# A change to a kernel

A Trainium2 kernel in raw Bass. Each change is traced through the code before it is run; then its result is given, and at the end why.

## The inputs

From the reference program:

~~~python
kernel_name = 'mk_cond_resid_d2_seqx_r4_a6ac93'
_drawn_inputs = setup_inputs
def setup_inputs(seed: int=0):
    np.random.seed(seed)
    _w = jnp.asarray
    def _rec_inputs():
        import jax
        import jax.numpy as jnp
        _rk = jax.random.key(seed)
        x = -0.000125 + 0.9999 * jax.random.normal(jax.random.fold_in(_rk, 1), (2, 1024, 256), jnp.float32)
        _lenS = 1024 - jax.random.randint(jax.random.fold_in(_rk, 7), (2,), 0, max(1, 1024 // 4) + 1, jnp.int32)
        _lenS2 = 1024 - jax.random.randint(jax.random.fold_in(_rk, 8), (2,), 0, max(1, 1024 // 4) + 1, jnp.int32)
        cond_1024 = 0.00513981 + 1.0024 * jax.random.normal(jax.random.fold_in(_rk, 11), (2, 256), jnp.float32)
        return (x, cond_1024)
    x, cond_1024 = _rec_inputs()
    def _L0_cond_setup():
        import jax, jax.numpy as jnp
        import numpy as np
        IN_FEATURES = 256
        OUT_FEATURES = 256
        BATCH = 32
        SEQ = 256
        EPS = 1e-08
        key = jax.random.key(seed)
        k1, k2, k3 = jax.random.split(key, 3)
        Efou = jax.random.normal(k1, (BATCH, SEQ, IN_FEATURES), dtype=jnp.float32)
        y = jax.random.normal(k2, (BATCH, IN_FEATURES), dtype=jnp.float32)
        weight = jax.random.normal(k3, (IN_FEATURES, OUT_FEATURES), dtype=jnp.float32)
        return {'Efou': Efou, 'y': y, 'weight': weight}
    _L0_cond_all = _L0_cond_setup()
    _L0_cond_in = {k: v for k, v in _L0_cond_all.items() if k in ('weight',)}
    del _L0_cond_all
    def _L1_cond_setup():
        import jax, jax.numpy as jnp
        import numpy as np
        import math
        N, T, D, H = (64, 128, 256, 256)
        key = jax.random.key(seed)
        k1, k2, k3, k4 = jax.random.split(key, 4)
        x = jax.random.normal(k1, (N, T, D), dtype=jnp.float32)
        h0 = jax.random.normal(k2, (N, H), dtype=jnp.float32)
        Wx = jax.random.normal(k3, (D, 4 * H), dtype=jnp.float32) / math.sqrt(D)
        Wh = jax.random.normal(k4, (H, 4 * H), dtype=jnp.float32) / math.sqrt(H)
        b = jnp.zeros((4 * H,), dtype=jnp.float32)
        return {'x': x, 'h0': h0, 'Wx': Wx, 'Wh': Wh, 'b': b}
    _L1_cond_all = _L1_cond_setup()
    _L1_cond_in = {k: v for k, v in _L1_cond_all.items() if k in ('Wx', 'Wh', 'b')}
    del _L1_cond_all
    return {'x': x, 'cond_1024': cond_1024, 'L0_cond_weight': _L0_cond_in['weight'], 'L1_cond_Wx': _L1_cond_in['Wx'], 'L1_cond_Wh': _L1_cond_in['Wh'], 'L1_cond_b': _L1_cond_in['b']}
def setup_inputs(seed=0):
    import zlib
    import numpy as np
    out = dict(_drawn_inputs(seed))
    spreads = {'L1_cond_b': (0.0, 0.355)}
    factors = {}
    for name, (base, spread) in spreads.items():
        noise = np.random.default_rng([zlib.crc32(name.encode()), seed]).standard_normal(out[name].shape)
        drawn = base * np.exp(spread * noise) if base else spread * noise
        out[name] = jnp.asarray(drawn.astype(out[name].dtype))
    for name, factor in factors.items():
        out[name] = (out[name] * factor).astype(out[name].dtype)
    return out
~~~

## The kernel

This version passes the check below. Lines that stand in the diff are not repeated here, as marked.

~~~python
from contextlib import ExitStack
import concourse.bass as bass
from concourse import mybir
F32 = mybir.dt.float32
F16 = mybir.dt.float16
BF16 = mybir.dt.bfloat16
U32 = mybir.dt.uint32
ALU = mybir.AluOpType
ACT = mybir.ActivationFunctionType
AX = mybir.AxisListType
P = 128
BANK = 512
UNROLL = 8
# ... lines 14 to 24 stand in the diff
    K = D // P
    M = wx.shape[1] // P
    G = M // K
# ... lines 28 to 33 stand in the diff
    with ExitStack() as ctx:
        def sb(name, shape, dt=F32):
            return ctx.enter_context(nc.sbuf_tensor(name, shape, dt))
        def sem(name):
            return ctx.enter_context(nc.semaphore(name))
        x_rows = sb("x_rows", [P, B * NT, D])
        w_sb = sb("w_sb", [P, K, D])
        wx_sb = sb("wx_sb", [P, K, G * D])
        wh_sb = sb("wh_sb", [P, K, G * D])
        small_rows = sb("small_rows", [NSMALL, P])
        ident = sb("ident", [P, P])
        ident_b = sb("ident_b", [P, P], BF16)
        ones_row = sb("ones_row", [1, P])
        small = sb("small", [P, NSMALL])
        ys = sb("ys", [P, B, K])
        ys2 = sb("ys2", [P, B, K])
        w2 = sb("w2", [P, K, D])
        wy = sb("wy", [P, B, K, D])
        var = sb("var", [P, CB])
        root = sb("root", [P, CB])
# ... lines 54 to 68 stand in the diff
        rest = sb("rest", [P, M * B, HALF])
        hring = sb("hring", [P, UNROLL, CB])
        sig_f = sb("sig_f", [P, CB])
        scan_in = sb("scan_in", [P, 6 * CB + 2 + 2])
        scan_a = scan_in[:, 0:3 * CB].rearrange("p (c s) -> p c s", s=3)
        scan_b = scan_in[:, 3 * CB + 2:6 * CB + 2].rearrange("p (c s) -> p c s", s=3)
        sig_ig = scan_in[:, 2:6 * CB + 2].rearrange("p (h c s) -> p h c s", h=2, s=3)[:, :, :, 0]
        scan_h = sb("scan_h", [P, CB, 3])
        h_parts = sb("h_parts", [P, 2, CB, 3], F16)
        y_cols = sb("y_cols", [P, B, UNROLL, K])
        y_rows = sb("y_rows", [P, QUAD])
        psum = ctx.enter_context(nc.psum_tensor("psum", [P, 8, BANK], F32))
        banks = [psum[:, i, :] for i in range(8)]
        sums = slice(2 * CB, 3 * CB)
        pre_f = banks[F_BANK][:, sums]
        pre_o = banks[O_BANK][:, 2 * CB:2 * CB + B]
        pre_g = banks[G_BANK][:, sums]
        pre_ig = psum[:, I_BANK:G_BANK + 1, sums]
        cell = banks[CELL][:, 0:3 * CB].rearrange("p (c s) -> p c s", s=3)
        s_x = [[sem(f"s_x{b}_{n}") for n in range(NB)] for b in range(B)]
        s_w, s_wx, s_wh, s_small = sem("s_w"), sem("s_wx"), sem("s_wh"), sem("s_small")
        s_zero, s_ident, s_identb, s_ones = sem("s_zero"), sem("s_ident"), sem("s_identb"), sem("s_ones")
        s_filled = sem("s_filled")
        s_act, s_dve = sem("s_act"), sem("s_dve")
        s_ys2, s_w2, s_wy = sem("s_ys2"), sem("s_w2"), sem("s_wy")
        s_wh2, s_wx2 = sem("s_wh2"), sem("s_wx2")
        s_wmax, s_scales = sem("s_wmax"), sem("s_scales")
# ... lines 96 to 101 stand in the diff
        hring_saved, pool_seen, store_seen = sem("hring_saved"), sem("pool_seen"), sem("store_seen")
        h_hi, h_lo, h_all = sem("h_hi"), sem("h_lo"), sem("h_all")
        f_mm, g_mm = sem("f_mm"), sem("g_mm")
        o0_mm, o_mm = sem("o0_mm"), sem("o_mm")
        f_sum, o0_sum = sem("f_sum"), sem("o0_sum")
        ig_in = sem("ig_in")
        f_act, o0_act, o_act = sem("f_act"), sem("o0_act"), sem("o_act")
        cell_in, c_done, t_done = sem("cell_in"), sem("c_done"), sem("t_done")
# ... lines 110 to 122 stand in the diff
        def read_out(g):
            who = groups[g][1]
            return (s_act if who == "act" else s_dve), sum(1 for _, e in groups[:g + 1] if e == who)
        def last_read(kind, n=None):
            found = {}
            for g, (what, who) in enumerate(groups):
                if what[0] == kind and (n is None or what[3] == n):
                    found[who] = read_out(g)
            return list(found.values())
        block = ctx.enter_context(nc.Block())
        @block.sync
# ... lines 134 to 145 stand in the diff
            sp.sem_inc(s_out, 2 * 16 * stores)
            with sp.Fori(0, NI) as i:
                sp.wait_ge(y_turned, i + 2)
                sp.sem_inc(store_seen, 1)
                for q in range(stores):
                    sp.dma_start(out_t[q, :, bass.ds(i * (UNROLL * K), UNROLL * K), :],
                                 y_rows[q * QUAD:(q + 1) * QUAD, :]).then_inc(s_out, 16)
            sp.wait_ge(s_out, 16 * stores * (NI + 2))
        @block.gpsimd
        def _(pool):
            nc.gpsimd.memset(ident[:, :], 0.0).then_inc(s_zero, 1)
            nc.gpsimd.memset(ones_row[:, :], 1.0).then_inc(s_ones, 1)
            pool.wait_ge(s_zero, 1)
            nc.gpsimd.affine_select(out=ident[:, :], in_=ident[:, :], compare_op=ALU.not_equal, fill=1.0,
# ... lines 160 to 166 stand in the diff
                return ap.rearrange("p (g c) s -> p g c s", g=G)
# ... lines 168 to 175 stand in the diff
                nc.gpsimd.tensor_tensor(res, src, parts(half, 0), ALU.subtract).then_inc(s_pool, 1)
                settle()
                nc.gpsimd.tensor_copy(parts(half, 1), res).then_inc(s_pool, 1)
                settle()
                nc.gpsimd.tensor_tensor(parts(half, 2), res, parts(half, 1), ALU.subtract).then_inc(ring_full, 1)
            def save(half, t0):
                columns = y_cols[:, :, half * HALF:(half + 1) * HALF, :].rearrange("p b s k -> p k b s")
                now = xt[:, :, :, bass.ds(t0, HALF)]
                nc.gpsimd.tensor_tensor(columns, now, hring[:, half * HALF:(half + 1) * HALF, :].rearrange("p s (k b) -> p k b s", b=B),
                                        ALU.add).then_inc(hring_saved, 1)
# ... lines 186 to 207 stand in the diff
                        pool.wait_ge(y_turned, i + 1)
                        pool.sem_inc(pool_seen, 1)
                    save(half, t + half * HALF)
            for half in range(2):
                pool.wait_ge(h_all, T - UNROLL + (half + 1) * HALF)
                if half == 0:
                    pool.wait_ge(y_turned, NI)
                save(half, T - UNROLL + half * HALF)
        @block.tensor
        def _(pe):
            def start_group(what):
                g = order[what]
                if g >= 8:
                    pe.wait_ge(*read_out(g - 8))
                return banks[g % 8]
            def mm(out_, lhs, rhs, first, last):
                return nc.tensor.matmul(out_, lhs, rhs, start=first, stop=last, skip_group_check=True)
            pe.wait_ge(s_ident, 1)
            pe.wait_ge(s_small, 32)
            nc.tensor.transpose(start_group(("small",))[:, 0:NSMALL], small_rows[:, :],
                                ident[0:NSMALL, 0:NSMALL]).then_inc(s_filled, 1)
            bank = start_group(("var",))
            pe.wait_ge(s_ys2, 1)
            pe.wait_ge(s_w2, 1)
            for m in range(K):
                for k in range(K):
                    last = mm(bank[:, m * B:(m + 1) * B], w2[:, k, m * P:(m + 1) * P], ys2[:, :, k], m == 0 and k == 0, k == K - 1)
            last.then_inc(s_filled, 1)
            def transpose_x(n):
                for b in range(B):
                    pe.wait_ge(s_x[b][n], 16)
                    for k in range(K):
                        bank = start_group(("xt", b, k, n))
                        for j in range(BANK // P):
# ... lines 242 to 256 stand in the diff
            h0 = small[:, 0:B * K].rearrange("p (b k) -> p b k", k=K)
            for m in range(M):
# ... lines 259 to 293 stand in the diff
                start = 2 * CB if bank == I_BANK else 0
                return banks[bank][:, start + B * first:start + B * last].rearrange("p (c b) -> p c b", b=B)
            def in_ring(gate, u, part, first, last):
                return ring[:, u, gate, part, B * first:B * last].rearrange("p (c b) -> p c b", b=B)
            def input_apart(gate, u, first, last):
                columns = apart(gate, first, last)
                mm(columns.rearrange("p c q b -> p q c b"), ident_b[:, :],
                   ring[:, u, gate, 0:2, B * first:B * last].rearrange("p q (c b) -> p q c b", b=B), True, True)
                return mm(columns[:, :, 0, :], ident_b[:, :], in_ring(gate, u, 2, first, last), False, True)
            def input_together(gate, bank, u, first, last):
                for part in range(3):
                    mm_ = mm(together(bank, first, last), ident_b[:, :], in_ring(gate, u, part, first, last), part == 0, True)
                return mm_
            def products(gate, bank, h_part, first, last):
                for c in range(first, last):
                    m = gate * K + c
                    for k in range(K):
                        for w_part in range(2):
                            mm_ = mm(together(bank, c, c + 1)[:, 0, :], wh_p[:, w_part, k, m * P:(m + 1) * P],
                                     h_parts[:, h_part, k * B:(k + 1) * B, 2], False, True)
                return mm_
            def products_apart(gate, first, last):
                for c in range(first, last):
                    m = gate * K + c
                    for k in range(K):
                        for w_part in range(2):
                            mm_ = mm(apart(gate, c, c + 1)[:, 0, :, :], wh_p[:, w_part, k, m * P:(m + 1) * P],
                                     h_parts[:, :, k * B:(k + 1) * B, 2], False, True)
                return mm_
            for gate_mm in (f_mm, g_mm, o0_mm, o_mm):
# ... lines 324 to 334 stand in the diff
                    input_apart(GATE_O, u, 0, 1)
# ... lines 336 to 341 stand in the diff
                    products_apart(GATE_F, 0, K).then_inc(f_mm, 1)
                    products_apart(GATE_G, 0, K).then_inc(g_mm, 1)
                    products(GATE_I, I_BANK, 1, 0, K).then_inc(ig_in, 1)
                    products_apart(GATE_O, 0, 1).then_inc(o0_mm, 1)
                    products(GATE_O, O_REST, 0, 1, K)
                    products(GATE_O, O_REST, 1, 1, K).then_inc(o_mm, 1)
        @block.vector
        def _(dve):
            chain = [0]
            def link(ins):
                chain[0] += 1
                ins.then_inc(s_chain, 1)
                dve.wait_ge(s_chain, chain[0])
            def group(what):
                dve.wait_ge(s_filled, order[what] + 1)
                return bank_of(what)
            dve.wait_ge(*read_out(order[("small",)]))
            link(nc.vector.tensor_scalar(ys[:, :, :], small[:, 0:B * K].rearrange("p (b k) -> p b k", k=K),
                                         1.0 / float(D) ** 0.5, None, ALU.mult))
# ... lines 361 to 372 stand in the diff
            bank = group(("var",))
            nc.vector.tensor_scalar(var[:, :], bank[:, 0:CB], EPS, None, ALU.add).then_inc(s_dve, 1)
            def read_x(n):
# ... lines 376 to 416 stand in the diff
            link(nc.vector.memset(scan_h[:, :, :], 0.0))
# ... lines 418 to 435 stand in the diff
            nc.vector.memset(cell, 0.0).then_inc(c_done, 1)
            def parts_of(gate, chunks):
                return banks[BANK_OF_GATE[gate]][:, 0:2 * B * chunks].rearrange("p (c q b) -> p c b q", b=B, q=2)
            def by_chunk(ap):
                return ap.rearrange("p (c b) -> p c b", b=B)
            def flat(ap):
                return ap.rearrange("p c s -> p (c s)")
            columns = y_cols[:, :, :, :].rearrange("p b s k -> p (b s k)")
            dve.sem_inc(f_sum, 1)
            dve.sem_inc(o0_sum, 1)
            with dve.Fori(0, NI) as i:
                t = i * UNROLL
                for u in range(UNROLL):
                    step = dve.snap(t + u + 2)
                    both = dve.snap((t + u + 1) * 2)
                    dve.wait_ge(f_mm, step)
                    nc.vector.tensor_reduce(by_chunk(pre_f), parts_of(GATE_F, K), AX.X, ALU.add).then_inc(f_sum, 1)
                    dve.wait_ge(g_mm, step)
                    nc.vector.tensor_reduce(by_chunk(pre_g), parts_of(GATE_G, K), AX.X, ALU.add).then_inc(ig_in, 1)
                    dve.wait_ge(f_act, step)
                    nc.vector.tensor_tensor(scan_b[:, :, 2], sig_f[:, :], cell[:, :, 2], ALU.mult).then_inc(cell_in, 1)
                    dve.wait_ge(o0_mm, step)
                    nc.vector.tensor_reduce(by_chunk(pre_o), parts_of(GATE_O, 1), AX.X, ALU.add).then_inc(o0_sum, 1)
                    dve.wait_ge(cell_in, both)
                    nc.vector.tensor_tensor_scan(flat(cell), flat(scan_a), flat(scan_b),
                                                 0.0, ALU.mult, ALU.add).then_inc(c_done, 1)
                    dve.wait_ge(t_done, step)
                    nc.vector.scalar_tensor_tensor(out=h_parts[:, 0, :, 2], in0=scan_h[:, :, 1], scalar=2.0 ** H_SCALE,
                                                   in1=scan_h[:, :, 2], op0=ALU.mult, op1=ALU.mult).then_inc(h_hi, 1)
                    dve.wait_ge(h_hi, step)
                    nc.vector.tensor_tensor_scan(flat(h_parts[:, 1, :, :]), flat(scan_h[:, :, :]), flat(h_parts[:, 0, :, :]),
                                                 0.0, ALU.mult, ALU.subtract).then_inc(h_lo, 1)
                    if u % HALF == 0:
                        dve.wait_ge(hring_saved, 2 * i + u // HALF + 1)
                    nc.vector.tensor_tensor(hring[:, u, :], scan_h[:, :, 1], scan_h[:, :, 2], ALU.mult).then_inc(h_all, 1)
                    if u == HALF:
                        dve.wait_ge(s_out, (i + 1) * (16 * (P // QUAD)))
                        nc.vector.transpose(y_rows[:, :], columns).then_inc(y_turned, 1)
            dve.wait_ge(hring_saved, 2 + 2 * NI)
            dve.wait_ge(s_out, 16 * (P // QUAD) * (NI + 1))
            nc.vector.transpose(y_rows[:, :], columns).then_inc(y_turned, 1)
        @block.scalar
        def _(act):
            act.dma_start(w_sb[:, :, :], w.rearrange("(k p) o -> p k o", p=P)).then_inc(s_w, 16)
            def group(what):
                act.wait_ge(s_filled, order[what] + 1)
                return bank_of(what)
            bank = group(("small",))
            nc.scalar.copy(small[:, :], bank[:, 0:NSMALL]).then_inc(s_act, 1)
            def read_x(n):
                for b in range(B):
                    bank = group(("xt", b, 1, n))
                    nc.scalar.copy(xt[:, 1, b, n * BANK:(n + 1) * BANK], bank[:, :]).then_inc(s_act, 1)
            def load_tables():
                nc.scalar.activation(sig_f[:, 0:1], scales[:, 0:1], ACT.Sigmoid).then_inc(s_table, 1)
                nc.scalar.activation(sig_f[:, 1:2], scales[:, 0:1], ACT.Tanh).then_inc(o_act, 1)
            act.wait_ge(*read_out(order[("var",)]))
            nc.scalar.activation(root[:, :], var[:, :], ACT.Sqrt).then_inc(s_var, 1)
# ... lines 494 to 516 stand in the diff
                    act.wait_ge(f_sum, step)
                    nc.scalar.activation(sig_f[:, :], pre_f, ACT.Sigmoid, scale=unscale).then_inc(f_act, 1)
                    act.wait_ge(ig_in, both)
                    nc.scalar.activation(sig_ig, pre_ig, ACT.Sigmoid, scale=unscale).then_inc(cell_in, 1)
                    act.wait_ge(o0_sum, step)
                    nc.scalar.activation(scan_h[:, 0:B, 1], pre_o, ACT.Sigmoid, scale=unscale).then_inc(o0_act, 1)
                    act.wait_ge(o_mm, step)
# ... lines 524 to 529 stand in the diff
    import numpy as _np
    import concourse.bacc as _bacc
    from concourse import mybir as _mybir
    from concourse.bass_utils import run_bass_kernel_spmd as _run
    nc = _bacc.Bacc("TRN2", target_bir_lowering=False, num_devices=1)
    arrays, args = {}, []
    for name in _INS:
        a = _np.ascontiguousarray(inputs[name])
        arrays[f"in_{name}_dram"] = a
        args.append(nc.dram_tensor(f"in_{name}_dram", a.shape, _mybir.dt.from_np(a.dtype), kind="ExternalInput").ap())
    for i, (shape, dtype) in enumerate(_OUTS):
        dt = _mybir.dt.from_np(_np.dtype(dtype))
        args.append(nc.dram_tensor(f"out_{i}_dram", shape, dt, kind="ExternalOutput").ap())
    cond_resid_lstm(nc, *args)
    r = _run(nc, [arrays], core_ids=[0])
    got = tuple(r.results[0][f"out_{i}_dram"] for i in range(len(_OUTS)))
    return got[0]
~~~

## The check

Each version is built for the chip and then run in the instruction-level simulator with its race detector on. The run must end, and the outputs must be finite and agree with the reference within bounds. A version can fail by a data race, a semaphore race, a deadlock, NaN or inf, wrong values, a read of memory that it has not written, or a refusal by the build. The simulator fills memory that was never written with NaN and refuses most reads of bytes that still belong to an earlier tile.

## Change 1, to the kernel above

~~~diff
--- before.py
+++ after.py
@@ -14,11 +14,13 @@
 HALF = UNROLL // 2
 EPS = 1e-8
 QUAD = 32
+LEAD = 17
+AHEAD = 2 * LEAD
 H_SCALE = 12
 W_TOP = 14
 EXPONENT = 0x7F800000
 GATE_I, GATE_F, GATE_O, GATE_G = range(4)
-I_BANK, G_BANK, F_BANK, O_BANK, O_REST, CELL, FREE, FREE_TOO = range(8)
+I_BANK, G_BANK, F_BANK, O_BANK, O_REST, CELL, X_BANK, UNUSED = range(8)
 BANK_OF_GATE = (I_BANK, F_BANK, O_BANK, G_BANK)
 def cond_resid_lstm(nc, x, cond, w, wx, wh, bias, out):
     B, T, D = x.shape
@@ -28,6 +30,8 @@
     CB = K * B
     NT = T // P
     NI = T // UNROLL
+    ITEMS = M * B
+    assert NI == (T // P) * ITEMS and LEAD == ITEMS + 1 and ITEMS & (ITEMS - 1) == 0 and NI & (NI - 1) == 0 and B == 2
     NB = T // BANK
     NSMALL = B * K + M
     assert D == K * P and G == 4 and T % BANK == 0 and T % UNROLL == 0
@@ -54,15 +58,20 @@
         d0 = sb("d0", [P, CB])
         d_tmp = sb("d_tmp", [P, 3, CB])
         d_sb = sb("d_sb", [P, CB])
-        wmax = sb("wmax", [P, 1])
-        wmax1 = sb("wmax1", [1, 2])
-        scales_row = sb("scales_row", [1, 2])
-        scales = sb("scales", [P, 2])
+        wmax = sb("wmax", [P, 2])
+        wmax1 = sb("wmax1", [1, 4])
+        scales_row = sb("scales_row", [1, 4])
+        scales = sb("scales", [P, 4])
+        x_unit = sb("x_unit", [P, 1])
         w_scale = sb("w_scale", [P, 1])
         bias_s = sb("bias_s", [P, M])
         h0wh = sb("h0wh", [P, M, B])
         xt = sb("xt", [P, K, B, T])
-        xw = sb("xw", [P, M, B, T])
+        xw = sb("xw", [P, NI, P])
+        wx_s = sb("wx_s", [P, K, G * D])
+        wx_p = sb("wx_p", [P, 2, K, G * D], F16)
+        x_p = sb("x_p", [P, 3, K, B, T], BF16)
+        x_rest = sb("x_rest", [P, K, B, AHEAD * UNROLL - P])
         wh_s = sb("wh_s", [P, K, G * D])
         wh_p = sb("wh_p", [P, 2, K, G * D], F16)
         ring = sb("ring", [P, UNROLL, G, 3, CB], BF16)
@@ -96,6 +105,8 @@
         s_chain = sem("s_chain")
         s_bias, s_var, s_whs = sem("s_bias"), sem("s_var"), sem("s_whs")
         s_wh_hi, s_wh_lo, s_start = sem("s_wh_hi"), sem("s_wh_lo"), sem("s_start")
+        s_wx_hi, s_wxs, s_wx_lo = sem("s_wx_hi"), sem("s_wxs"), sem("s_wx_lo")
+        x_split, x_mm, x_read, act_seen = sem("x_split"), sem("x_mm"), sem("x_read"), sem("act_seen")
         s_table = sem("s_table")
         s_pool = sem("s_pool")
         ring_full, ring_used = sem("ring_full"), sem("ring_used")
@@ -110,13 +121,12 @@
         y_turned, s_out = sem("y_turned"), sem("s_out")
         def per_bank(kind, n):
             return [((kind, b, k, n), "act" if kind == "xt" and k else "dve") for b in range(B) for k in range(K)]
-        groups = [(("small",), "act"), (("var",), "dve"), (("h0wh",), "dve"), (("wmax",), "dve")]
-        groups += per_bank("xt", 0) + [(("scales",), "dve")]
-        for n in range(1, NB):
+        groups = [(("small",), "act"), (("var",), "dve")]
+        for n in range(NB):
             groups += per_bank("xt", n)
-        for n in range(NB):
-            groups += per_bank("x1", n)
-        groups += [(("xw", b, m, n), "act" if m % 2 else "dve") for n in range(NB) for b in range(B) for m in range(M)]
+        first_x1 = per_bank("x1", 1)
+        groups += per_bank("x1", 0) + [(("wmax",), "dve")] + first_x1[:K] + [(("scales",), "dve")] + first_x1[K:]
+        groups += [(("h0wh",), "dve")] + [(("xw", v), "dve") for v in range(LEAD)]
         order = {what: g for g, (what, _) in enumerate(groups)}
         def bank_of(what):
             return banks[order[what] % 8]
@@ -134,12 +144,12 @@
         def _(sp):
             sp.dma_start(small_rows[0:B * K, :], cond.rearrange("b (k p) -> (b k) p", p=P)).then_inc(s_small, 16)
             sp.dma_start(small_rows[B * K:NSMALL, :], bias.rearrange("(m p) -> m p", p=P)).then_inc(s_small, 16)
-            sp.dma_start(wh_sb[:, :, :], wh.rearrange("(k p) o -> p k o", p=P)).then_inc(s_wh, 16)
             tiles = BANK // P
             for n in range(NB):
                 for b in range(B):
                     sp.dma_start(x_rows[:, b * NT + n * tiles:b * NT + (n + 1) * tiles, :],
                                  x[b, n * BANK:(n + 1) * BANK].rearrange("(n p) d -> p n d", p=P)).then_inc(s_x[b][n], 16)
+            sp.dma_start(wh_sb[:, :, :], wh.rearrange("(k p) o -> p k o", p=P)).then_inc(s_wh, 16)
             sp.dma_start(wx_sb[:, :, :], wx.rearrange("(k p) o -> p k o", p=P)).then_inc(s_wx, 16)
             out_t = out.rearrange("b t (k q i) -> q b (t k) i", k=K, i=QUAD)
             stores = P // QUAD
@@ -160,7 +170,13 @@
                                     base=0, pattern=[[-1, P]], channel_multiplier=1).then_inc(s_ident, 1)
             pool.wait_ge(s_ident, 1)
             nc.gpsimd.tensor_copy(ident_b[:, :], ident[:, :]).then_inc(s_identb, 1)
-            xw_t = xw[:, :, :, :].rearrange("p m b t -> p (m b) t")
+            def xw_of_step(t0):
+                block, inside = t0 // P, t0 % P
+                if not isinstance(t0, int):
+                    block, inside = pool.snap(block * ITEMS), pool.snap(inside)
+                else:
+                    block = block * ITEMS
+                return xw[:, bass.ds(block, ITEMS), bass.ds(inside, HALF)]
             def parts(half, part):
                 return ring[:, half * HALF:(half + 1) * HALF, :, part, :].rearrange("p s g c -> p g c s")
             def by_gate(ap):
@@ -168,8 +184,9 @@
             def settle():
                 pool.wait_ge(s_pool, 1)
                 pool.sem_inc(s_pool, -1)
-            def split(half, t0):
-                src = by_gate(xw_t[:, :, bass.ds(t0, HALF)])
+            def split(half, turn):
+                t0 = pool.snap(turn * UNROLL + half * HALF) if not isinstance(turn, int) else turn * UNROLL + half * HALF
+                src = by_gate(xw_of_step(t0))
                 res = by_gate(rest[:, :, :])
                 nc.gpsimd.tensor_copy(parts(half, 0), src).then_inc(s_pool, 1)
                 settle()
@@ -186,22 +203,34 @@
             nc.gpsimd.memset(y_cols[:, :, :, :], 0.0).then_inc(hring_saved, 2)
             pool.wait_ge(s_wx, 16)
             nc.gpsimd.tensor_scalar(wx_sb[:, :, GATE_G * D:G * D], wx_sb[:, :, GATE_G * D:G * D], 2.0, None, ALU.mult).then_inc(s_wx2, 1)
-            pool.wait_ge(s_whs, 1)
-            pool.wait_ge(s_wh_hi, 1)
-            nc.gpsimd.tensor_tensor(wh_p[:, 1, :, :], wh_s[:, :, :], wh_p[:, 0, :, :], ALU.subtract).then_inc(s_wh_lo, 1)
-            for s, v in last_read("xw", 0):
+            for s, v in last_read("xw"):
                 pool.wait_ge(s, v)
             pool.wait_ge(s_start, 1)
             split(0, 0)
-            split(1, HALF)
-            for s, v in last_read("xw"):
-                pool.wait_ge(s, v)
+            split(1, 0)
+            def split_x(turn):
+                t0 = pool.snap(((turn + AHEAD) % NI) * UNROLL)
+                now = xt[:, :, :, bass.ds(t0, UNROLL)].rearrange("p k b t -> p (k b) t")
+                res = x_rest[:, :, :, 0:UNROLL].rearrange("p k b t -> p (k b) t")
+                part = [x_p[:, q, :, :, bass.ds(t0, UNROLL)].rearrange("p k b t -> p (k b) t") for q in range(3)]
+                nc.gpsimd.tensor_copy(part[0], now).then_inc(s_pool, 1)
+                settle()
+                nc.gpsimd.tensor_tensor(res, now, part[0], ALU.subtract).then_inc(s_pool, 1)
+                settle()
+                nc.gpsimd.tensor_copy(part[1], res).then_inc(s_pool, 1)
+                settle()
+                nc.gpsimd.tensor_tensor(part[2], res, part[1], ALU.subtract).then_inc(x_split, 1)
             with pool.Fori(0, NI - 1) as i:
                 t = i * UNROLL
                 for half in range(2):
                     pool.wait_ge(ring_used, 1)
                     pool.sem_inc(ring_used, -1)
-                    split(half, t + UNROLL + half * HALF)
+                    if half == 0:
+                        pool.wait_ge(x_read, i + 1)
+                        pool.sem_inc(pool_seen, 1)
+                    split(half, i + 1)
+                    if half == 0:
+                        split_x(i)
                     pool.wait_ge(h_all, t + (half + 1) * HALF)
                     pool.sem_inc(pool_seen, 1)
                     if half == 0:
@@ -242,15 +271,29 @@
                             last = nc.tensor.transpose(bank[:, j * P:(j + 1) * P],
                                                        x_rows[:, b * NT + n * (BANK // P) + j, k * P:(k + 1) * P], ident[:, :])
                         last.then_inc(s_filled, 1)
-            def project_x(n):
+            def project_x(n, batches):
                 for s, v in last_read("xt", n):
                     pe.wait_ge(s, v)
-                for b in range(B):
+                for b in batches:
                     for m in range(K):
                         bank = start_group(("x1", b, m, n))
                         for k in range(K):
                             last = mm(bank[:, :], wy[:, b, k, m * P:(m + 1) * P], xt[:, k, b, n * BANK:(n + 1) * BANK], k == 0, k == K - 1)
                         last.then_inc(s_filled, 1)
+            for n in range(NB):
+                transpose_x(n)
+            pe.wait_ge(s_wy, B * K)
+            project_x(0, range(B))
+            bank = start_group(("wmax",))
+            pe.wait_ge(s_wmax, 2)
+            nc.tensor.transpose(bank[0:1, 0:P], wmax[:, 0:1], ident[:, :])
+            nc.tensor.transpose(bank[0:1, P:2 * P], wmax[:, 1:2], ident[:, :]).then_inc(s_filled, 1)
+            project_x(1, [0])
+            bank = start_group(("scales",))
+            pe.wait_ge(s_scales, 4)
+            pe.wait_ge(s_ones, 1)
+            mm(bank[:, 0:4], ones_row[:, :], scales_row[:, :], True, True).then_inc(s_filled, 1)
+            project_x(1, range(1, B))
             bank = start_group(("h0wh",))
             pe.wait_ge(s_wh2, 1)
             pe.wait_ge(*read_out(order[("small",)]))
@@ -259,35 +302,23 @@
                 for k in range(K):
                     last = mm(bank[:, m * B:(m + 1) * B], wh_sb[:, k, m * P:(m + 1) * P], h0[:, :, k], m == 0 and k == 0, k == K - 1)
             last.then_inc(s_filled, 1)
-            bank = start_group(("wmax",))
-            pe.wait_ge(s_wmax, 1)
-            nc.tensor.transpose(bank[0:1, 0:P], wmax[:, :], ident[:, :]).then_inc(s_filled, 1)
-            transpose_x(0)
-            bank = start_group(("scales",))
-            pe.wait_ge(s_scales, 2)
-            pe.wait_ge(s_ones, 1)
-            mm(bank[:, 0:2], ones_row[:, :], scales_row[:, :], True, True).then_inc(s_filled, 1)
-            for n in range(1, NB):
-                transpose_x(n)
-            pe.wait_ge(s_wy, B * K)
-            for n in range(NB):
-                project_x(n)
             pe.wait_ge(s_wx, 16)
             pe.wait_ge(s_wx2, 1)
-            for n in range(NB):
-                for s, v in last_read("x1", n):
-                    pe.wait_ge(s, v)
-                for b in range(B):
-                    for m in range(M):
-                        bank = start_group(("xw", b, m, n))
-                        for k in range(K):
-                            last = mm(bank[:, :], wx_sb[:, k, m * P:(m + 1) * P], xt[:, k, b, n * BANK:(n + 1) * BANK], k == 0, k == K - 1)
-                        last.then_inc(s_filled, 1)
+            for s, v in last_read("x1", 0):
+                pe.wait_ge(s, v)
+            for v in range(LEAD):
+                block, m, b = v // ITEMS, (v // B) % M, v % B
+                bank = start_group(("xw", v))
+                for k in range(K):
+                    last = mm(bank[:, 0:P], wx_sb[:, k, m * P:(m + 1) * P], xt[:, k, b, block * P:(block + 1) * P], k == 0, k == K - 1)
+                last.then_inc(s_filled, 1)
             for s, v in last_read("xw"):
                 pe.wait_ge(s, v)
             pe.wait_ge(s_wh_hi, 1)
             pe.wait_ge(s_wh_lo, 1)
             pe.wait_ge(s_identb, 1)
+            pe.wait_ge(s_wx_hi, 1)
+            pe.wait_ge(s_wx_lo, 1)
             def apart(gate, first, last):
                 return banks[BANK_OF_GATE[gate]][:, 2 * B * first:2 * B * last].rearrange("p (c q b) -> p c q b", q=2, b=B)
             def together(bank, first, last):
@@ -324,11 +355,28 @@
                 pe.sem_inc(gate_mm, 1)
             with pe.Fori(0, NI) as i:
                 t = i * UNROLL
+                item = pe.snap((i + LEAD) % NI)
+                weights = pe.snap(((item // B) % M) * P)
+                rows = pe.snap((item % B) * T + (item // ITEMS) * P)
+                terms = [(k, w_part, x_part) for k in range(K) for w_part in range(2) for x_part in range(3)]
+                def project(n):
+                    k, w_part, x_part = terms[n]
+                    return mm(banks[X_BANK][:, 0:P], wx_p[:, w_part, k, bass.ds(weights, P)],
+                              x_p[:, x_part, k, :, :].rearrange("p b t -> p (b t)")[:, bass.ds(rows, P)], n == 0, n == len(terms) - 1)
+                done = 0
                 for u in range(UNROLL):
                     if u % HALF == 0:
                         pe.wait_ge(ring_full, 2 * i + u // HALF + 1)
+                    if u == 0:
+                        pe.wait_ge(x_split, i + 1)
+                        pe.wait_ge(x_read, i + 1)
+                    pe.wait_ge(f_act, t + u + 1)
+                    input_apart(GATE_F, u, 0, K)
+                    last = project(done)
+                    done += 1
+                    if done == len(terms):
+                        last.then_inc(x_mm, 1)
                     pe.wait_ge(c_done, t + u + 1)
-                    input_apart(GATE_F, u, 0, K)
                     input_apart(GATE_G, u, 0, K)
                     input_together(GATE_I, I_BANK, u, 0, K)
                     pe.wait_ge(o_act, t + u + 1)
@@ -336,6 +384,9 @@
                     last = input_together(GATE_O, O_REST, u, 1, K)
                     if u % HALF == HALF - 1:
                         last.then_inc(ring_used, 1)
+                    if u % 2 == 0:
+                        project(done)
+                        done += 1
                     pe.wait_ge(h_hi, t + u + 1)
                     products(GATE_I, I_BANK, 0, 0, K)
                     pe.wait_ge(h_lo, t + u + 1)
@@ -361,12 +412,6 @@
             nc.vector.tensor_tensor(ys2[:, :, :], ys[:, :, :], ys[:, :, :], ALU.mult).then_inc(s_ys2, 1)
             dve.wait_ge(s_w, 16)
             nc.vector.tensor_tensor(w2[:, :, :], w_sb[:, :, :], w_sb[:, :, :], ALU.mult).then_inc(s_w2, 1)
-            dve.wait_ge(s_wh, 16)
-            nc.vector.tensor_scalar(wh_sb[:, :, GATE_G * D:G * D], wh_sb[:, :, GATE_G * D:G * D], 2.0, None, ALU.mult).then_inc(s_wh2, 1)
-            nc.vector.tensor_scalar(small[:, B * K + GATE_G * K:NSMALL], small[:, B * K + GATE_G * K:NSMALL],
-                                    2.0, None, ALU.mult).then_inc(s_wh2, 1)
-            dve.wait_ge(s_wh2, 2)
-            nc.vector.tensor_reduce(wmax[:, :], wh_sb[:, :, :], AX.XY, ALU.max, apply_absolute_value=True).then_inc(s_wmax, 1)
             for b in range(B):
                 for k in range(K):
                     nc.vector.tensor_scalar(wy[:, b, k, :], w_sb[:, k, :], ys[:, b, k:k + 1], None, ALU.mult).then_inc(s_wy, 1)
@@ -376,41 +421,61 @@
                 for b in range(B):
                     bank = group(("xt", b, 0, n))
                     nc.vector.tensor_copy(xt[:, 0, b, n * BANK:(n + 1) * BANK], bank[:, :]).then_inc(s_dve, 1)
-            def add_projection(n):
+            def add_projection(n, batches):
                 for s, v in last_read("xt", n):
                     dve.wait_ge(s, v)
-                for b in range(B):
+                for b in batches:
                     dve.wait_ge(s_filled, order[("x1", b, K - 1, n)] + 1)
                     for m in range(K):
                         now = xt[:, m, b, n * BANK:(n + 1) * BANK]
                         nc.vector.scalar_tensor_tensor(out=now, in0=bank_of(("x1", b, m, n))[:, :], scalar=d_sb[:, m * B + b:m * B + b + 1],
                                                        in1=now, op0=ALU.mult, op1=ALU.add).then_inc(s_dve, 1)
-            bank = group(("h0wh",))
-            nc.vector.tensor_copy(h0wh[:, :, :], bank[:, 0:M * B].rearrange("p (m b) -> p m b", b=B)).then_inc(s_dve, 1)
+            read_x(0)
             dve.wait_ge(s_var, 1)
             link(nc.vector.reciprocal(d0[:, :], root[:, :]))
             link(nc.vector.tensor_tensor(d_tmp[:, 0, :], d0[:, :], d0[:, :], ALU.mult))
             link(nc.vector.tensor_tensor(d_tmp[:, 1, :], d_tmp[:, 0, :], var[:, :], ALU.mult))
             link(nc.vector.tensor_scalar(d_tmp[:, 2, :], d_tmp[:, 1, :], -0.5, 1.5, ALU.mult, ALU.add))
             link(nc.vector.tensor_tensor(d_sb[:, :], d_tmp[:, 2, :], d0[:, :], ALU.mult))
+            for n in range(1, NB):
+                read_x(n)
+            dve.wait_ge(s_wh, 16)
+            nc.vector.tensor_scalar(wh_sb[:, :, GATE_G * D:G * D], wh_sb[:, :, GATE_G * D:G * D], 2.0, None, ALU.mult).then_inc(s_wh2, 1)
+            nc.vector.tensor_scalar(small[:, B * K + GATE_G * K:NSMALL], small[:, B * K + GATE_G * K:NSMALL],
+                                    2.0, None, ALU.mult).then_inc(s_wh2, 1)
+            dve.wait_ge(s_wh2, 2)
+            nc.vector.tensor_reduce(wmax[:, 0:1], wh_sb[:, :, :], AX.XY, ALU.max, apply_absolute_value=True).then_inc(s_wmax, 1)
+            dve.wait_ge(s_wx, 16)
+            dve.wait_ge(s_wx2, 1)
+            nc.vector.tensor_reduce(wmax[:, 1:2], wx_sb[:, :, :], AX.XY, ALU.max, apply_absolute_value=True).then_inc(s_wmax, 1)
+            add_projection(0, range(B))
+            for q, v in last_read("x1", 0):
+                dve.wait_ge(q, v)
+            soon = slice(P, AHEAD * UNROLL)
+            link(nc.vector.tensor_copy(x_p[:, 0, :, :, soon], xt[:, :, :, soon]))
+            link(nc.vector.tensor_tensor(x_rest[:, :, :, :], xt[:, :, :, soon], x_p[:, 0, :, :, soon], ALU.subtract))
+            link(nc.vector.tensor_copy(x_p[:, 1, :, :, soon], x_rest[:, :, :, :]))
+            nc.vector.tensor_tensor(x_p[:, 2, :, :, soon], x_rest[:, :, :, :], x_p[:, 1, :, :, soon], ALU.subtract).then_inc(x_split, 1)
             bank = group(("wmax",))
-            nc.vector.tensor_reduce(wmax1[:, 0:1], bank[0:1, 0:P], AX.X, ALU.max).then_inc(s_dve, 1)
+            nc.vector.tensor_reduce(wmax1[:, 0:2], bank[0:1, 0:2 * P].rearrange("p (w n) -> p w n", w=2), AX.X, ALU.max).then_inc(s_dve, 1)
             dve.wait_ge(*read_out(order[("wmax",)]))
-            link(nc.vector.tensor_scalar(wmax1[:, 0:1], wmax1[:, 0:1], 4.0, None, ALU.max))
-            link(nc.vector.tensor_scalar(wmax1[:, 0:1].bitcast(U32), wmax1[:, 0:1].bitcast(U32), EXPONENT, None, ALU.bitwise_and))
-            link(nc.vector.tensor_scalar(wmax1[:, 1:2].bitcast(U32), wmax1[:, 0:1].bitcast(U32), EXPONENT, None, ALU.bitwise_xor))
-            nc.vector.tensor_scalar(scales_row[:, 0:1], wmax1[:, 1:2], 2.0 ** (W_TOP - 1 + H_SCALE), None, ALU.mult).then_inc(s_scales, 1)
+            link(nc.vector.tensor_scalar(wmax1[:, 0:2], wmax1[:, 0:2], 4.0, None, ALU.max))
+            link(nc.vector.tensor_scalar(wmax1[:, 0:2].bitcast(U32), wmax1[:, 0:2].bitcast(U32), EXPONENT, None, ALU.bitwise_and))
+            link(nc.vector.tensor_scalar(wmax1[:, 2:4].bitcast(U32), wmax1[:, 0:2].bitcast(U32), EXPONENT, None, ALU.bitwise_xor))
+            nc.vector.tensor_scalar(scales_row[:, 0:1], wmax1[:, 2:3], 2.0 ** (W_TOP - 1 + H_SCALE), None, ALU.mult).then_inc(s_scales, 1)
             nc.vector.tensor_scalar(scales_row[:, 1:2], wmax1[:, 0:1], 2.0 ** -(W_TOP + H_SCALE), None, ALU.mult).then_inc(s_scales, 1)
-            read_x(0)
+            nc.vector.tensor_scalar(scales_row[:, 2:3], wmax1[:, 3:4], 2.0 ** (W_TOP - 1), None, ALU.mult).then_inc(s_scales, 1)
+            nc.vector.tensor_scalar(scales_row[:, 3:4], wmax1[:, 1:2], 2.0 ** -W_TOP, None, ALU.mult).then_inc(s_scales, 1)
+            add_projection(1, [0])
             bank = group(("scales",))
-            nc.vector.tensor_copy(scales[:, :], bank[:, 0:2]).then_inc(s_dve, 1)
+            nc.vector.tensor_copy(scales[:, :], bank[:, 0:4]).then_inc(s_dve, 1)
             dve.wait_ge(*read_out(order[("scales",)]))
             nc.vector.tensor_scalar(w_scale[:, :], scales[:, 0:1], 2.0 ** -H_SCALE, None, ALU.mult).then_inc(s_bias, 1)
             nc.vector.tensor_scalar(bias_s[:, :], small[:, B * K:NSMALL], scales[:, 0:1], None, ALU.mult).then_inc(s_bias, 1)
-            for n in range(1, NB):
-                read_x(n)
-            for n in range(NB):
-                add_projection(n)
+            nc.vector.tensor_tensor(x_unit[:, :], scales[:, 0:1], scales[:, 3:4], ALU.mult).then_inc(s_bias, 1)
+            add_projection(1, range(1, B))
+            bank = group(("h0wh",))
+            nc.vector.tensor_copy(h0wh[:, :, :], bank[:, 0:M * B].rearrange("p (m b) -> p m b", b=B)).then_inc(s_dve, 1)
             link(nc.vector.memset(scan_in[:, :], 0.0))
             nc.vector.memset(scan_a[:, :, 1], 2.0)
             nc.vector.memset(scan_b[:, :, 1], -1.0)
@@ -418,18 +483,22 @@
             link(nc.vector.memset(h_parts[:, :, :, :], 0.0))
             nc.vector.memset(h_parts[:, 0, :, 0], -2.0 ** H_SCALE).then_inc(h_hi, 1)
             dve.wait_ge(h_hi, 1)
-            dve.wait_ge(s_bias, 2)
-            for n in range(NB):
-                for b in range(B):
-                    for m in range(0, M, 2):
-                        bank = group(("xw", b, m, n))
-                        nc.vector.tensor_scalar(xw[:, m, b, n * BANK:(n + 1) * BANK], bank[:, :], scales[:, 0:1],
-                                                bias_s[:, m:m + 1], ALU.mult, ALU.add).then_inc(s_dve, 1)
-                if n == 0:
-                    for s, v in last_read("xw", 0):
-                        dve.wait_ge(s, v)
-                    nc.vector.scalar_tensor_tensor(out=xw[:, :, :, 0], in0=h0wh[:, :, :], scalar=scales[:, 0:1],
-                                                   in1=xw[:, :, :, 0], op0=ALU.mult, op1=ALU.add).then_inc(s_start, 1)
+            dve.wait_ge(s_bias, 3)
+            def read_xw(v):
+                bank = group(("xw", v))
+                m = (v // B) % M
+                nc.vector.tensor_scalar(xw[:, v, :], bank[:, 0:P], scales[:, 0:1], bias_s[:, m:m + 1], ALU.mult, ALU.add).then_inc(s_dve, 1)
+            for v in range(LEAD):
+                read_xw(v)
+            dve.wait_ge(*read_out(order[("xw", ITEMS - 1)]))
+            nc.vector.scalar_tensor_tensor(out=xw[:, 0:ITEMS, 0], in0=h0wh[:, :, :].rearrange("p m b -> p (m b)"), scalar=scales[:, 0:1],
+                                           in1=xw[:, 0:ITEMS, 0], op0=ALU.mult, op1=ALU.add).then_inc(s_start, 1)
+            dve.wait_ge(s_wh_hi, 1)
+            dve.wait_ge(s_whs, 1)
+            nc.vector.tensor_tensor(wh_p[:, 1, :, :], wh_s[:, :, :], wh_p[:, 0, :, :], ALU.subtract).then_inc(s_wh_lo, 1)
+            dve.wait_ge(s_wx_hi, 1)
+            dve.wait_ge(s_wxs, 1)
+            nc.vector.tensor_tensor(wx_p[:, 1, :, :], wx_s[:, :, :], wx_p[:, 0, :, :], ALU.subtract).then_inc(s_wx_lo, 1)
             for s, v in last_read("xw"):
                 dve.wait_ge(s, v)
             nc.vector.memset(pre_f, 0.0).then_inc(h_lo, 1)
@@ -494,23 +563,22 @@
             for n in range(NB):
                 read_x(n)
             act.wait_ge(s_wh2, 1)
-            act.wait_ge(s_bias, 2)
+            act.wait_ge(s_bias, 3)
             nc.scalar.activation(wh_p[:, 0, :, :], wh_sb[:, :, :], ACT.Copy, scale=w_scale[:, :]).then_inc(s_wh_hi, 1)
             nc.scalar.activation(wh_s[:, :, :], wh_sb[:, :, :], ACT.Copy, scale=w_scale[:, :]).then_inc(s_whs, 1)
-            for n in range(NB):
-                for b in range(B):
-                    for m in range(1, M, 2):
-                        bank = group(("xw", b, m, n))
-                        nc.scalar.activation(xw[:, m, b, n * BANK:(n + 1) * BANK], bank[:, :], ACT.Identity,
-                                             bias=bias_s[:, m:m + 1], scale=scales[:, 0:1]).then_inc(s_act, 1)
-                        if n == NB - 1 and b == B - 1 and m == 1:
-                            load_tables()
+            act.wait_ge(s_wx2, 1)
+            nc.scalar.activation(wx_p[:, 0, :, :], wx_sb[:, :, :], ACT.Copy, scale=scales[:, 2:3]).then_inc(s_wx_hi, 1)
+            nc.scalar.activation(wx_s[:, :, :], wx_sb[:, :, :], ACT.Copy, scale=scales[:, 2:3]).then_inc(s_wxs, 1)
+            load_tables()
             unscale = act.alloc_register("unscale")
             act.reg_load(unscale, scales[0:1, 1:2].bitcast(U32))
             act.sem_inc(f_act, 1)
             act.sem_inc(t_done, 1)
+            act.sem_inc(x_read, 1)
             with act.Fori(0, NI) as i:
                 t = i * UNROLL
+                item = act.snap((i + LEAD) % NI)
+                chunk = act.snap((item // B) % M)
                 for u in range(UNROLL):
                     step = act.snap(t + u + 2)
                     both = act.snap((t + u + 1) * 2)
@@ -524,6 +592,11 @@
                     nc.scalar.activation(scan_h[:, B:CB, 1], banks[O_REST][:, B:CB], ACT.Sigmoid, scale=unscale).then_inc(o_act, 1)
                     act.wait_ge(c_done, step)
                     nc.scalar.activation(scan_h[:, :, 2], cell[:, :, 2], ACT.Tanh).then_inc(t_done, 1)
+                    if u == UNROLL - 1:
+                        act.wait_ge(x_mm, i + 1)
+                        act.sem_inc(act_seen, 1)
+                        nc.scalar.activation(xw[:, bass.ds(item, 1), :].rearrange("p n t -> p (n t)"), banks[X_BANK][:, 0:P], ACT.Identity,
+                                             bias=bias_s[:, bass.ds(chunk, 1)], scale=x_unit[:, :]).then_inc(x_read, 1)
 _INS = ['x', 'cond_1024', 'L0_cond_weight', 'L1_cond_Wx', 'L1_cond_Wh', 'L1_cond_b']
 _OUTS = [((2, 1024, 256), 'float32')]
 def kernel(**inputs):
~~~

### Trace

Step 1. The diff, hunk by hunk.
- Constants: LEAD 17, AHEAD 34; bank 6 becomes X_BANK.
- Shape asserts with ITEMS = 16.
- Buffers: wmax, wmax1 and scales widened; x_unit, wx_s, wx_p (F16), x_p (BF16) and x_rest added; xw is [P, 128, 128].
- Semaphores s_wx_hi, s_wxs, s_wx_lo, x_split, x_mm, x_read, act_seen.
- `groups` reordered; only 17 xw groups remain.
- Sync: the wh load moves behind the x loads.
- Pool: new xw indexing, `split_x`, and the x_read wait; the wh low part leaves.
- PE prologue reordered; PE loop gains `project`, and the F input moves ahead of the c_done wait.
- DVE: reordered prologue, first x_p split, xw reads, both low parts.
- ACT: wx parts in the prologue, one xw item per turn in the loop.

Step 2. Sizes: B=2, K=2, M=8, T=1024, NI=128, so NI = 8*16 and LEAD = 17 hold. Growth per partition is wx_s 8 KiB, wx_p 8, x_p 24, x_rest about 2.3. With x_rows 16, xw 64, xt 16, weights and their parts about 40, the sum lies near 180 KiB, well below 208.

Step 3. Does the group numbering match both sides? small 0, var 1, xt 2 to 9, x1 n=0 at 10 to 13, wmax 14, x1 (n=1, b=0) 15 and 16, scales 17, x1 (n=1, b=1) 18 and 19, h0wh 20, xw 21 to 37. PE fills in that order with one s_filled increment each (wmax only on its second transpose). DVE reads var, xt k=0, x1, wmax, x1, scales, x1, h0wh, xw in the same order, so `read_out` counts agree. PE at wmax needs `s_wmax` 2, from DVE after wh, wx and s_wx2, none of which needs a later PE group. PE at scales needs four s_scales increments, and four are issued. No cycle.

Step 4. Are the scales inverse? The masked maximum is 2^e and the xor gives 2^(1-e). Column 2 is 2^(14-e) and column 3 is 2^(e-14). `x_unit` is the h scale times column 3, so a projected item gets the scale of the DVE-read items. The scaled weight stays below 2^15, inside fp16. The matmul mixes F16 weights with BF16 x; the Trainium skill does not say that this is refused, so some risk stays.

Step 5. Does PE read x_p columns that are written? DVE writes columns 128 to 271 with one x_split. PE turn i needs x_split i+1, so columns up to (i+34)*8 exist. i=0: item 17, block 1, needs up to 256, has 272. i=15: item 32, block 2, needs 384, has 392. i=111: item 0, block 0, columns 0 to 127, written by split turns 94 to 109. i=127 needs 128; the pool runs 127 turns, plus one gives 128. `split_x(i)` writes in block (i+34)//16 while PE turn i reads block (i+17)//16; the arguments differ by 17, so the blocks differ, modulo 8 too. Closed.

Step 6. xw: pool turn i reads block (i+1)//16 after x_read i+1, meaning ACT turns up to i-1. i=15: block 1, last item 31, written by ACT turn 14. ACT turn i writes item i+17, one block ahead. Items 0 to 16 come from DVE, and step 0 is corrected under s_start, which the pool awaits. Item v = m*2+b matches the old (m b) order. `inside` never exceeds 124, so four columns fit.

Step 7. `project`: one term per u and one more at u = 0, 2, 4, 6 make 12, equal to K*2*3. The twelfth is the first at u=7, where x_mm is incremented. ACT waits x_mm i+1 at its u=7, after a Tanh that already needs PE's step 7. The next turn's start in X_BANK waits x_read i+2. Bank 6 held groups 6, 14, 22 and 30, all read before `last_read("xw")` releases PE. No conflict there.

Step 8. The F move. Now `pe.wait_ge(f_act, t + u + 1)` precedes `input_apart(GATE_F, u, 0, K)`, where c_done stood before. Middle trip, u=3 of turn 5: the count 44 is reached when ACT has finished step 42's sigmoid of pre_f, and that followed the DVE reduce through f_sum. Every F_BANK user of the previous step is behind it, so the steady state holds.

Step 9. First trip: t+u+1 = 1. Who supplies it? `act.sem_inc(f_act, 1)` after load_tables, which says nothing about the end of DVE's prologue. But DVE writes F_BANK in its prologue: `nc.vector.memset(pre_f, 0.0).then_inc(h_lo, 1)`, followed by `nc.vector.memset(cell, 0.0).then_inc(c_done, 1)`. Before the change, c_done 1 came after both in DVE order and so fenced PE from that memset. Does another wait replace it?

Step 10. PE's waits before its first F matmul: last_read xw, s_wh_hi, s_wh_lo, s_identb, s_wx_hi, s_wx_lo, ring_full 1, x_split 1, x_read 1, f_act 1. The latest DVE instruction among these is the s_wx_lo subtract, which comes before the pre_f memset. ring_full comes from the pool after s_start, earlier still; x_read and f_act are ACT's own bare increments. PE's waits on c_done and h_lo both come after the F matmul. So nothing orders the memset of F_BANK columns 8 to 11 with PE's write of columns 0 to 7 of the same bank in all quadrants. Both are released by about the same event, the end of the wx_lo subtract.

Step 11. Does the disjoint column range save it? The Trainium skill's PSUM page states that TensorE and VectorE on one bank and quadrant at once raise PSUM_COLLISION even at different columns, and that the colliding VectorE write is mostly dropped. So disjoint columns do not help. The value of pre_f would not matter, since the reduce overwrites it; the fault is the conflict itself.

Step 12. Other moved reads: ACT reads wx_sb after s_wx2, with the pool having waited s_wx; DVE's low parts wait both hi and full copies. x_rest is reused by the pool only after later DVE reads signalled. These close.

Step 13. Weighing: the one gap found is the first-trip F_BANK pair, DVE memset against PE's opening F matmul, unordered on every schedule. A detector that checks order by bank should report it; one that looks only at bytes or at actual overlap would let it through, and then the rest appears consistent. Lesser doubts are the mixed F16 and BF16 matmul and the run-time offsets. The forecast is a PSUM bank conflict.

Verdict before the run: it fails with a data race (chance of passing: 40 in 100).

### Result

The version failed with a data race.

~~~text
PsumBankConflict: PSUM bank conflict (core 0): PE WRITE(psum) and the earlier DVE WRITE(psum) both use PSUM bank 2, partitions 0-31, and nothing orders them: the earlier instruction is DVE instruction #73 and engine PE is only synchronized with DVE instructions through #72.
Prior Instruction I-1186 : DVE Memset wait:S[s_dve]>=33 out=[dt.float32@psum_set+1032:[[4096, 128], [1, 4]]] mode=Const constant=0  update:S[h_lo]++1
Current Instruction I-450 :  PE Matmult wait:S[f_act]>=R[PE_tmp_447] out=[dt.float32@psum_set+1024:[[4096, 128], [2, 2], [4, 2], [1, 2]]] in=[dt.bfloat16@ring_set+12:[[384, 128], [1, 8]], dt.bfloat16@ident_b_set:[[128, 128], [1, 128]]] start_tensor_calc=True stop_tensor_calc=True tile_size=(128, 128) tile_position=(0, 0) 
~~~

## Trying a fix

Steps 9 and 10 found it. DVE instruction #73 is the `pre_f` memset (I-1186, `h_lo`), and I-450 is the first `GATE_F` matmul, which waits on `f_act`; both write bank 2. PE needs `h_lo` 1 once before its loop, leaving the moved input ahead of `c_done`.

~~~diff
--- before.py
+++ after.py
@@ -320,4 +320,5 @@
             pe.wait_ge(s_wx_hi, 1)
             pe.wait_ge(s_wx_lo, 1)
+            pe.wait_ge(h_lo, 1)
             def apart(gate, first, last):
                 return banks[BANK_OF_GATE[gate]][:, 2 * B * first:2 * B * last].rearrange("p (c q b) -> p c q b", q=2, b=B)
~~~

The memset itself raises `h_lo` to 1, so the prologue wait orders it before every matmul of the loop. From the second step on, `f_act` covers the reads of bank 2. No loop count changes, and the memset needs nothing that PE does after the new wait, so no deadlock follows. The remaining risk is a fault hidden so far: the F16 by BF16 products of `project`, their run-time offsets, or an order in the new item traffic. Chance of passing: 79 in 100.

The patched version passed the check.

The run confirms that the pair was the only fault the check could find; the patched version was not run on a chip. The patch cures the fault: `pe.wait_ge(h_lo, 1)` waits for the `pre_f` memset itself, so it asks for no order beyond the one missing. It rules out only the overlap of PE's opening F matmul with that memset, which the bank does not allow, and keeps the move ahead of `c_done` on all trips.

## Why change 1 failed

The rule that decides the case is that two engines' accesses to one PSUM bank in the same 32-partition quadrant need an order even where their columns are disjoint. Before the change, the wait on `c_done` gave that order on the first trip: its count 1 comes from the memset of `cell`, which DVE issues after the memset of `pre_f`.

A run on the chip could be affected: the Trainium skill's PSUM page says that an overlap of two engines in one bank and quadrant, even at disjoint columns, raises PSUM_COLLISION, and that a colliding VectorE write is mostly dropped. Whether the two overlap in time was not run.

The trace in hindsight. Steps 9 and 10 decided the case and hold. Columns 8 to 11 against 0 to 7 agree with the message's offsets 1032 and 1024. Recounted, the group numbers 0 to 37, the x_split trips, the twelve terms and the x_read counts hold as well. The patched version settles the doubts about F16 weights against BF16 x, run-time offsets and the space sum, for the build and simulator only. Step 2's total was an estimate, as it left the small buffers out. The trace named no second fault, and the run showed none.

To carry over. When a matmul is moved ahead of a semaphore wait, check on the first trip which engine supplies the count of the wait that remains, and whether it still orders the other engines' prologue accesses, reads and writes, to the same PSUM bank and quadrant, other columns included.
